# A change to a kernel

A Trainium2 kernel in raw Bass. Each change is traced through the code before it is run; then its result is given, and at the end why.

## The inputs

The reference program's inputs, by name, type and shape:

~~~text
x: float32 [3125, 256]
src: int32 [50000]
dst: int32 [50000]
L0_gnn_W: float32 [256, 256]
L0_gnn_b: float32 [256]
L1_gnn_Wq: float32 [256, 256]
L1_gnn_bq: float32 [256]
L1_gnn_Wk: float32 [256, 256]
L1_gnn_bk: float32 [256]
L1_gnn_Wv: float32 [256, 256]
L1_gnn_bv: float32 [256]
L1_gnn_Wskip: float32 [256, 256]
L1_gnn_bskip: float32 [256]
L1_gnn_Wgate: float32 [1, 768]
L1_gnn_bgate: float32 [1]
L1_gnn_ln_w: float32 [256]
L1_gnn_ln_b: float32 [256]
L1_gnn_prelu_a: float32 []
L2_gnn_weight: float32 [256, 256]
L2_gnn_attn_l: float32 [4, 64]
L2_gnn_attn_r: float32 [4, 64]
L3_gnn_W1: float32 [256, 256]
L3_gnn_b1: float32 [256]
L3_gnn_W2: float32 [256, 256]
L3_gnn_b2: float32 [256]
~~~

## The kernel

This version passes the check below. Parts that the changes do not touch are left out, as marked.

~~~python
from contextlib import ExitStack
import concourse.bass as bass
from concourse import mybir
F32 = mybir.dt.float32
BF16 = mybir.dt.bfloat16
I32 = mybir.dt.int32
ALU = mybir.AluOpType
ACT = mybir.ActivationFunctionType
X_AXIS = mybir.AxisListType.X
P = 128
N = 3125
E = 50000
D = 256
H = 4
HD = D // H
NT = 26
USED = -(-N // P)
TAIL = N - (USED - 1) * P
ROWS = 392
FULL_ROWS = E // P
PAD_ROW = ROWS - 1
PAD_DST = 1 << 20
NW = 416
WG = 104
GRP = 8
RING = 2 * GRP
ITER = NW // RING
AW = D + 2 * H
BIG = 1.0e30
EPS = 1e-5
NPAIR = NT // 2
TABLES = 4
SW = D + 1
def gnn_kernel(nc, x, edges, edges_t, w_all, w_l2, bias, attn, wgate, scalars, out):
    ctx = ExitStack()
    with ctx:
        def sb(name, shape, dt=F32):
            return ctx.enter_context(nc.sbuf_tensor(name, shape, dt))
        def sem(name):
            return ctx.enter_context(nc.semaphore(name))
        def table(name, width):
            return nc.dram_tensor(name, [NT * P, width], F32).ap()
        y0_table = table("y0_table", D)
        q_table = table("q_table", D)
        v_table = table("v_table", D)
        l2_table = table("l2_table", AW)
        al_table = table("al_table", H)
        sums = [nc.dram_tensor(f"sums{n}", [NT * P + P, SW], F32).ap() for n in range(TABLES)]
        edge_rows = nc.dram_tensor("edge_rows", [ROWS, 2 * P], I32).ap()
        src_rows = nc.dram_tensor("src_rows", [NW, P], F32).ap()
        feat = sb("feat", [P, NT, D])
        acc = [sb(f"acc{n}", [P, NT, AW]) for n in range(2)]
        aux = sb("aux", [P, NT, D])
        ring = sb("ring", [P, RING, D + H])
        mask = sb("mask", [P, 2, GRP, P])
        maskT = sb("maskT", [P, GRP, P])
        pairs = sb("pairs", [P, 2 * GRP * P])
        w_sb = sb("w_sb", [P, 2, 7 * D])
        w2_sb = sb("w2_sb", [P, 2, AW])
        bias_bc = sb("bias_bc", [P, 9 * D])
        wgate_bc = sb("wgate_bc", [P, 3 * D])
        scal_bc = sb("scal_bc", [P, 2])
        stage = sb("stage", [P, 2, D])
        xT = sb("xT", [P, 2, 2, P])
        ident = sb("ident", [P, P])
        ones = sb("ones", [P, P])
# ... lines 67 to 91 left out
        dsq = sb("dsq", [P, NT])
        dinv = sb("dinv", [P, NT])
# ... lines 94 to 101 left out
        mv = sb("mv", [P, NT, 2])
        sd = sb("sd", [P, NT])
        rstd = sb("rstd", [P, NT])
        small = sb("small", [P, 4, NT])
        ral = sb("ral", [P, NT, H])
        alpha = sb("alpha", [P, NT, H])
        den4 = sb("den4", [P, NT, H])
        eps_col = sb("eps_col", [P, 1])
# ... lines 110 to 113 left out
        spare_row = sb("spare_row", [P, 1])
        def within(tensor, at, shape, dt=F32):
            words = 1
            for n in shape[1:]:
                words *= n
            flat = tensor[:] if len(tensor.shape) == 2 else tensor[:].rearrange("p t f -> p (t f)")
            flat = flat[0:shape[0], at:at + words]
            flat = flat if dt == F32 else flat.bitcast(dt)
            names = "xyz"[:len(shape) - 1]
            sizes = dict(zip(names, shape[1:]))
            sizes.pop(names[0])
            return flat.rearrange(f"p ({' '.join(names)}) -> p {' '.join(names)}", **sizes) if len(names) > 1 else flat
        NB = NW // 32
# ... lines 127 to 178 left out
        ps = ctx.enter_context(nc.psum_tensor("ps", [P, 8, 512], F32))
        ps_flat = ps[:].rearrange("p b c -> p (b c)")
        in_edges, in_x, in_w = sem("in_edges"), sem("in_x"), sem("in_w")
        rows_got, l2_got, out_stored = sem("rows_got"), sem("l2_got"), sem("out_stored")
        y0_stored, qv_stored, l2_stored, rows_stored = (sem("y0_stored"), sem("qv_stored"),
                                                      sem("l2_stored"), sem("rows_stored"))
        zeros_ready, cleared = sem("zeros_ready"), sem("cleared")
        row_in = [sem(f"row_in{n}") for n in range(2)]
        summed_in = [sem(f"summed_in{n}") for n in range(TABLES)]
# ... lines 188 to 193 left out
        var_ready, rooted, feat_ready = sem("var_ready"), sem("rooted"), sem("feat_ready")
        logit_ready, gate_ready = sem("logit_ready"), sem("gate_ready")
        l2_logits, l2_exps = sem("l2_logits"), sem("l2_exps")
        y0_ready, qv_ready, ks_ready = sem("y0_ready"), sem("qv_ready"), sem("ks_ready")
        l2_ready, y3_ready, out_ready = sem("l2_ready"), sem("y3_ready"), sem("out_ready")
        dinv_ready = sem("dinv_ready")
        runs_cleared, in_runs, falls_ready = sem("runs_cleared"), sem("in_runs"), sem("falls_ready")
# ... lines 201 to 212 left out
        staged = sem("staged")
        turned = sem("turned")
        xT_ready = sem("xT_ready")
        projected = sem("projected")
        evacuated = sem("evacuated")
        block_turned, block_out = sem("block_turned"), sem("block_out")
        AGG0, SCORE, ATT, SPREAD = range(4)
        mask_ready = [sem(f"mask_ready{n}") for n in range(4)]
        summed = {n: sem(f"summed{n}") for n in (AGG0, ATT)}
        added = {n: sem(f"added{n}") for n in (AGG0, ATT)}
        maskT_full = {n: sem(f"maskT_full{n}") for n in (SCORE, SPREAD)}
        maskT_ready = {n: sem(f"maskT_ready{n}") for n in (SCORE, SPREAD)}
        prod_ready = sem("prod_ready")
        k_ready, scored = sem("k_ready"), sem("scored")
        ev_ready = sem("ev_ready")
        same_made, idx_steps = sem("same_made"), sem("idx_steps")
        same_ready, dup_full, idx_ready = sem("same_ready"), sem("dup_full"), sem("idx_ready")
        row_full, row_out, group_in = sem("row_full"), sem("row_out"), sem("group_in")
        chunk_used, tri_ready, srcf_ready = sem("chunk_used"), sem("tri_ready"), sem("srcf_ready")
        XW, QV, K, SKIP, L2P, L3P = range(6)
        NGRP = NW // GRP
        GATHERS = [AGG0, SCORE, ATT]
        HALF = NT // 2
        def part(n):
            return acc[n // 2][:, (n % 2) * HALF:(n % 2 + 1) * HALF, :]
        block = ctx.enter_context(nc.Block())
        @block.sync
        def _(sp):
# ... lines 241 to 257 left out
            def store(table_ap, src, done):
                sp.dma_start(table_ap.rearrange("(t p) f -> p t f", p=P), src).then_inc(done, 16)
# ... lines 260 to 267 left out
                def load_row(row):
                    sp.dma_start(row_i, edges[row, :].rearrange("r e -> (r e)").partition_broadcast(P)
                                 ).then_inc(row_loaded, 16)
# ... lines 271 to 275 left out
            sp.wait_ge(rowsf_ready, 1)
            sp.dma_start(src_rows.rearrange("(g p) e -> p g e", p=WG), rows_f[:, :, 0:P]).then_inc(rows_stored, 16)
            sp.wait_ge(y0_ready, HALF + 1)
            store(y0_table, aux[:], y0_stored)
            sp.wait_ge(qv_ready, 1)
            store(q_table, acc[0][:, :, 0:D], qv_stored)
            store(v_table, acc[1][:, :, 0:D], qv_stored)
            sp.wait_ge(l2_ready, 1)
            store(l2_table, acc[0][:], l2_stored)
            with nc.allow_non_contiguous_dma(reason="16 bytes of each node, once"):
                store(al_table, acc[0][:, :, D + H:AW], l2_stored)
            def load_sources(start_row, half):
                sp.dma_start(src_row[:, half, :, :].rearrange("p w e -> p (w e)"),
                             src_rows[start_row, :].rearrange("w e -> (w e)").partition_broadcast(P)
                             ).then_inc(row_in[half], 16)
            sp.wait_ge(srcf_ready, 1)
            sp.wait_ge(rows_stored, 16)
            load_sources(slice(0, GRP), 0)
            load_sources(slice(GRP, 2 * GRP), 1)
# ... lines 295 to 318 left out
        def _(pool):
# ... lines 320 to 346 left out
                def put_edges(n):
                    pool.sem_inc(pool_steps, 1)
                    pool.indirect_dma_start(out=edge_rows.rearrange("r (e s) -> (r e) s", s=2), in_=pair_i[0:n, :],
                                            out_offset=bass.IndirectOffsetOnAxis(ap=rank_i[0:n, :], axis=0),
                                            in_offset=None).then_inc(edge_put, 16)
# ... lines 352 to 363 left out
            def gathers(loop, table_ap, free, per_group, later):
                before = GATHERS.index(loop) * NGRP
                with pool.Fori(0, ITER) as i:
                    for half in range(2):
                        pool.wait_ge(free, i * (2 * per_group) + (half * per_group + later))
                        pool.sem_inc(pool_steps, 1)
                        pool.tensor_copy(idx_stage[:, half, :],
                                         srcT[:, bass.ds(i * RING + half * GRP, GRP)]).then_inc(idx_staged, 1)
                        pool.wait_ge(idx_staged, i * 2 + (before + half + 1))
                        pool.sem_inc(pool_steps, 1)
                        for j in range(GRP):
                            slot = half * GRP + j
                            pool.indirect_dma_start(
                                out=ring[:, slot, 0:D], out_offset=None, in_=table_ap,
                                in_offset=bass.IndirectOffsetOnAxis(ap=idx_stage[:, half, j:j + 1], axis=0),
                            ).then_inc(got[slot], 16)
            pool.wait_ge(y0_stored, 16)
            gathers(AGG0, y0_table, summed[AGG0], GRP, GRP)
            pool.wait_ge(qv_stored, 32)
            gathers(SCORE, q_table, scored, 4, 0)
            pool.wait_ge(scored, 4 + NW // 2)
            gathers(ATT, v_table, summed[ATT], GRP, GRP)
            pool.wait_ge(l2_stored, 32)
            for t in range(USED):
                pool.indirect_dma_start(out=acc[1][:, t, :], out_offset=None, in_=l2_table,
# ... lines 389 to 415 left out
        def _(act):
            act.wait_ge(const_ready, 9)
            def turn_nodes(proj, features):
                base = proj * NT
                act.wait_ge(feat_ready, features)
                with act.Fori(0, NPAIR) as i:
                    for a in range(2):
                        nc.scalar.copy(stage[:, a, :], feat[:, bass.ds(i * 2 + a, 1), :]
                                       .rearrange("p a b -> p (a b)")).then_inc(staged, 1)
                    for a in range(2):
                        act.wait_ge(turned, i * 2 + (base + a + 1))
                        act.wait_ge(projected, i * 2 + (base + a + 1))
                        nc.scalar.copy(xT[:, a, :, :].rearrange("p k n -> p (k n)"),
                                       ps[:, a, 0:2 * P]).then_inc(xT_ready, 1)
            def blocks_out(first, dst):
                for g in range(NB):
                    act.wait_ge(block_turned, first + g + 1)
                    src = ps[:, (first + g) % 2, 0:P]
                    if len(dst(g).shape) == 3:
                        src = src.rearrange("p (w h) -> p w h", h=H)
                    nc.scalar.copy(dst(g), src).then_inc(block_out, 1)
            def root(n):
                act.wait_ge(var_ready, n)
                nc.scalar.activation(sd[:], mv[:, :, 1], ACT.Sqrt, bias=eps_col[:, 0:1]).then_inc(rooted, 1)
            act.sem_inc(evacuated, 2)
            act.wait_ge(in_x, 32)
            with act.Fori(0, NPAIR) as i:
# ... lines 443 to 445 left out
                for a in range(2):
                    act.wait_ge(turned, i * 2 + (a + 1))
                    act.wait_ge(projected, i * 2 + (a + 1))
                    nc.scalar.copy(xT[:, a, :, :].rearrange("p k n -> p (k n)"),
                                   ps[:, a, 0:2 * P]).then_inc(xT_ready, 1)
                for a in range(2):
                    act.wait_ge(projected, i * 2 + (a + 3))
                    nc.scalar.copy(aux[:, bass.ds(i * 2 + a, 1), :].rearrange("p a b -> p (a b)"),
                                   ps[:, 2 + a, 0:D]).then_inc(evacuated, 1)
            act.wait_ge(deg_ready, 1)
            nc.scalar.activation(dsq[:], deg[:], ACT.Sqrt, bias=ones[:, 0:1]).then_inc(deg_rooted, 1)
            act.wait_ge(dinv_ready, 1)
            act.wait_ge(evacuated, 2 + NT)
            for t in range(HALF, NT):
                nc.scalar.mul(aux[:, t, :], aux[:, t, :], dinv[:, t:t + 1]).then_inc(y0_ready, 1)
            blocks_out(0, lambda g: turnedT[:, g, :])
            root(1)
            turn_nodes(QV, 1)
            turn_nodes(K, 1)
            act.sem_inc(maskT_ready[SCORE], 2)
            with act.Fori(0, NGRP) as g:
                for half in range(2):
                    act.wait_ge(maskT_full[SCORE], g * 2 + (half + 1))
                    act.wait_ge(k_ready, g * 4 + 4)
                    nc.scalar.copy(maskT[:, half * 4:half * 4 + 4, :].rearrange("p a b -> p (a b)"),
                                   ps[:, half, :]).then_inc(maskT_ready[SCORE], 1)
            blocks_out(NB, lambda g: turnedT[:, g, :])
            act.wait_ge(less_m, 1)
            nc.scalar.activation(turnedT, turnedT, ACT.Exp, scale=HD ** -0.5).then_inc(exps_ready, 1)
            blocks_out(2 * NB, lambda g: score[:, g * 32:g * 32 + 32, :])
            with act.Fori(0, NT) as t:
                nc.scalar.copy(stage[:, 0, :], feat[:, bass.ds(t, 1), :]
                               .rearrange("p a b -> p (a b)")).then_inc(staged, 1)
                act.wait_ge(turned, t + (SKIP * NT + 1))
                nc.scalar.copy(xT[:, 0, :, :].rearrange("p k n -> p (k n)"),
                               ps[:, 0, 0:2 * P]).then_inc(xT_ready, 1)
                act.wait_ge(projected, t + (SKIP * NT + 3))
                nc.scalar.copy(aux[:, bass.ds(t, 1), :].rearrange("p a b -> p (a b)"),
                               ps[:, 1, 0:D]).then_inc(evacuated, 1)
            act.wait_ge(logit_ready, 1)
            nc.scalar.activation(small[:, 2, :], small[:, 0, :], ACT.Sigmoid,
                                 bias=scal_bc[:, 1:2]).then_inc(gate_ready, 1)
            root(2)
            root(3)
            turn_nodes(L2P, 2)
            act.wait_ge(l2_logits, 1)
            nc.scalar.activation(alpha[:], ral[:], ACT.Exp).then_inc(l2_exps, 1)
            root(4)
            turn_nodes(L3P, 3)
            act.sem_inc(maskT_ready[SPREAD], 2)
            act.sem_inc(row_out, 4)
            with act.Fori(0, ITER) as i:
                for side in range(2):
                    for half in range(2):
                        act.wait_ge(maskT_full[SPREAD], i * 4 + (side * 2 + half + 1))
                        act.wait_ge(row_full, i * RING + side * GRP)
                        nc.scalar.copy(maskT[:, half * 4:half * 4 + 4, :].rearrange("p a b -> p (a b)"),
                                       ps[:, half, :]).then_inc(maskT_ready[SPREAD], 1)
                    act.wait_ge(group_in, i * 2 + side)
                    for j in range(GRP):
                        act.wait_ge(row_full, i * RING + (side * GRP + j + 1))
                        nc.scalar.copy(ring[:, side * GRP + j, 0:SW], ps[:, 2 + j % 4, 0:SW]).then_inc(row_out, 1)
            root(5)
            root(6)
        @block.tensor
        def _(pe):
            pe.wait_ge(const_ready, 9)
            pe.wait_ge(ones_ready, 1)
            pe.sem_inc(projected, 2)
            def project(proj, w, c0, n):
                base = proj * NT
                with pe.Fori(0, NPAIR) as i:
                    for a in range(2):
                        pe.wait_ge(staged, i * 2 + (base + a + 1))
                        pe.transpose(ps[:, a, 0:P], stage[:, a, 0:P], ident[:])
                        pe.transpose(ps[:, a, P:2 * P], stage[:, a, P:2 * P], ident[:]).then_inc(turned, 1)
                    for a in range(2):
                        pe.wait_ge(xT_ready, i * 2 + (base + a + 1))
                        pe.wait_ge(evacuated, i * 2 + (base + a + 1))
                        pe.matmul(ps[:, 2 + a, 0:n], xT[:, a, 0, :], w[:, 0, c0:c0 + n], start=True, stop=False)
                        pe.matmul(ps[:, 2 + a, 0:n], xT[:, a, 1, :], w[:, 1, c0:c0 + n],
                                  start=False, stop=True).then_inc(projected, 1)
            def turn_blocks(first, src):
                for g in range(NB):
                    if first + g >= 2:
                        pe.wait_ge(block_out, first + g - 1)
                    pe.transpose(ps[:, (first + g) % 2, 0:P], src(g), ident[:]).then_inc(block_turned, 1)
            def spread_ends(n):
                pe.wait_ge(ends_ready, n)
                for side in range(2):
                    mm = pe.matmul(ps[:, 2 + side, 0:NW], same_head[:],
                                   ends[:, side, :, :].rearrange("p b n -> p (b n)"), start=True, stop=True)
                mm.then_inc(ends_spread, 1)
            def aggregate(loop, banks, width, beside=None):
                before = GATHERS.index(loop) * ITER * 16
                pe.sem_inc(summed[loop], RING)
                with pe.Fori(0, ITER) as i:
                    for half in range(2):
                        pe.wait_ge(mask_ready[loop], i * 2 + (half + 1))
                        for j in range(GRP):
                            slot = half * GRP + j
                            if loop == ATT:
                                pe.wait_ge(ev_ready, i * GRP + (half * 4 + j // 2 + 1))
                            else:
                                pe.wait_ge(got[slot], i * 16 + (before + 16))
                            pe.wait_ge(added[loop], i * RING + (slot + 1))
                            pe.matmul(ps[:, 8 - banks + j % banks, 0:width], mask[:, half, j, :],
                                      ring[:, slot, 0:width],
                                      start=True, stop=True).then_inc(summed[loop], 1)
                            if beside and j % 2 == 1:
                                beside(i, half * 4 + j // 2)
            def turn_masks(loop, i, half):
                pe.wait_ge(mask_ready[loop], i * 2 + (half + 1))
                pe.wait_ge(maskT_ready[loop], i * 4 + (2 * half + 2))
                for j in range(GRP):
                    tr = pe.transpose(ps[:, j // 4, (j % 4) * P:(j % 4 + 1) * P], mask[:, half, j, :], ident[:])
                    if j % 4 == 3:
                        tr.then_inc(maskT_full[loop], 1)
                pe.wait_ge(maskT_ready[loop], i * 4 + (2 * half + 4))
            pe.matmul(ps[:, 7, 0:NT], zero_b, zero_b[:, 0:NT], start=True, stop=False, skip_group_check=True)
            def count(i, group):
                pe.wait_ge(place_ready, i * 4 + (group + 1))
                for j in range(GRP):
                    mm = pe.matmul(ps[:, 7, 0:NT], at_place[:, group, j, :],
                                   in_tile[:, bass.ds(i * (4 * GRP) + group * GRP + j, 1), :]
                                   .rearrange("p a b -> p (a b)"),
                                   start=False, stop=False, skip_group_check=True)
                mm.then_inc(counted, 1)
# ... lines 574 to 603 left out
                def look_up(n):
                    pe.matmul(ps[0:n, 4, 0:NT], place_hotT[:, 0:n], next_rank, start=True, stop=True)
                    pe.matmul(ps[:, 5, 0:NT], place_hot[0:n, :], tile_hot[0:n, :], start=True,
                              stop=True).then_inc(looked_up, 1)
# ... lines 608 to 621 left out
            tr.then_inc(rowsT_ready, 1)
            pe.wait_ge(evacuated, 2 + NT)
            pe.wait_ge(keys_ready, 1)
            turn_blocks(0, lambda g: key4[:, g * 32:g * 32 + 32, :].rearrange("p a b -> p (a b)"))
            spread_ends(1)
            pe.wait_ge(y0_stored, 16)
            pe.wait_ge(starts_ready, 1)
            aggregate(AGG0, 8, D)
            pe.wait_ge(added[AGG0], 8 + NW)
            project(QV, w_sb, D, 2 * D)
            project(K, w_sb, 3 * D, D)
            pe.wait_ge(ks_ready, 1)
            pe.sem_inc(k_ready, 4)
            tile_regs = [pe.alloc_register(f"k_tile{j}") for j in range(GRP)]
            with pe.Fori(0, ITER) as i:
                for half in range(2):
# ... lines 638 to 640 left out
                    for j in range(GRP):
# ... lines 642 to 645 left out
                                       start=True, stop=True)
                        if j % 2 == 1:
                            mm.then_inc(k_ready, 1)
            pe.wait_ge(scored, 4 + NW // 2)
            turn_blocks(NB, lambda g: score[:, g * 32:g * 32 + 32, :].rearrange("p a b -> p (a b)"))
            spread_ends(2)
            pe.wait_ge(block_out, 2 * NB)
            pe.wait_ge(exps_ready, 1)
            turn_blocks(2 * NB, lambda g: turnedT[:, g, :])
            def skip(t, step):
                if step == 0:
                    pe.wait_ge(staged, t + (SKIP * NT + 1))
                    pe.wait_ge(xT_ready, t + SKIP * NT)
                    pe.transpose(ps[:, 0, 0:P], stage[:, 0, 0:P], ident[:])
                    pe.transpose(ps[:, 0, P:2 * P], stage[:, 0, P:2 * P], ident[:]).then_inc(turned, 1)
                elif step == 4:
                    pe.wait_ge(xT_ready, t + (SKIP * NT + 1))
                    pe.wait_ge(evacuated, t + (SKIP * NT + 2))
                    pe.matmul(ps[:, 1, 0:D], xT[:, 0, 0, :], w_sb[:, 0, 4 * D:5 * D], start=True, stop=False)
                    pe.matmul(ps[:, 1, 0:D], xT[:, 0, 1, :], w_sb[:, 1, 4 * D:5 * D], start=False, stop=False)
                    pe.matmul(ps[:, 1, 0:D], ones[0:1, :], bias_bc[0:1, 4 * D:5 * D], start=False,
                              stop=True).then_inc(projected, 1)
            aggregate(ATT, 4, D + H, skip)
            pe.wait_ge(added[ATT], 4 + NW)
            project(L2P, w2_sb, 0, AW)
            project(L3P, w_sb, 5 * D, 2 * D)
            pe.wait_ge(y3_ready, 1)
            with pe.Fori(0, ITER) as i:
                for half in range(2):
# ... lines 675 to 677 left out
                    pe.wait_ge(same_ready, i * 2 + (half + 1))
                    pe.wait_ge(maskT_ready[SPREAD], i * 4 + (2 * half + 2))
                    for j in range(GRP):
                        mm = pe.matmul(ps[:, j // 4, (j % 4) * P:(j % 4 + 1) * P], mask[:, half, j, :],
# ... lines 682 to 695 left out
        def _(v):
            chain = [0]
            def link(ins):
                chain[0] += 1
                ins.then_inc(dve_seq, 1)
                v.wait_ge(dve_seq, chain[0])
            def bias(n, count=1):
                return bias_bc[:, n * D:(n + count) * D]
            def over_tiles(row, tiles=NT):
                return row.unsqueeze(1).to_broadcast([P, tiles, row.shape[-1]])
# ... lines 706 to 746 left out
            with v.If_ne(unsorted, 0):
                sort_step = sem("sort_step")
                made = [0]
                def then(ins, j=None):
                    made[0] += 1
                    ins.then_inc(sort_step, 1)
                    v.wait_ge(sort_step, made[0] if j is None else j * STEPS + made[0])
# ... lines 754 to 757 left out
                STEPS = 9
# ... lines 759 to 826 left out
            def evacuate(proj, write):
                base = proj * NT
                with v.Fori(0, NPAIR) as i:
                    for a in range(2):
                        v.wait_ge(projected, i * 2 + (base + a + 3))
                        write(a, lambda t: t[:, bass.ds(i * 2 + a, 1), :].rearrange("p a b -> p (a b)")
                              ).then_inc(evacuated, 1)
                v.wait_ge(evacuated, 2 + base + NT)
# ... lines 835 to 843 left out
            def make_mask(loop, slot, at):
                shape3 = [P, GRP, P]
                return v.tensor_tensor(mask[:, slot, :, :], iota_d[:].unsqueeze(1).to_broadcast(shape3),
                                       dstl[:, at].unsqueeze(2).to_broadcast(shape3),
                                       ALU.is_equal).then_inc(mask_ready[loop], 1)
            def mask_loop(loop, slot_free, per_group, later, group):
                make_mask(loop, 0, slice(0, GRP))
                with v.Fori(0, ITER) as i:
                    for half in range(2):
                        v.wait_ge(slot_free, i * (2 * per_group) + (half * per_group + later))
                        make_mask(loop, 1 - half, bass.ds(i * RING + (half + 1) * GRP, GRP))
                        if group:
                            group(i, half)
            def per_node(col, width=D):
                return col.unsqueeze(2).to_broadcast([P, NT, width])
# ... lines 859 to 875 left out
            def spread_ends(rows, n):
                for side, e in enumerate((0, P - 1)):
                    ins = v.tensor_tensor(ends[:, side, :, :], lane[:].unsqueeze(1).to_broadcast([P, NB, 32]),
                                          rows[:, :, e].unsqueeze(2).to_broadcast([P, NB, 32]), ALU.mult)
                ins.then_inc(ends_ready, 1)
                v.wait_ge(ends_spread, n)
            first, last = ps[:, 2, 0:NW], ps[:, 3, 0:NW]
# ... lines 883 to 889 left out
            link(v.tensor_tensor(one_seg[:], one_seg[:], last, ALU.not_equal))
            link(v.tensor_scalar(one_seg[:], one_seg[:], -BIG, None, ALU.mult))
            v.sem_inc(starts_ready, 1)
            link(v.memset(acc[1][:], 0.0))
            tile_regs = [v.alloc_register(f"add_tile{j}") for j in range(GRP)]
            def add_group(loop, i, half, width, full, free, bank):
                v.load(tile_regs, tile_i[0:1, bass.ds(i * RING + half * GRP, GRP)])
                for j in range(GRP):
                    t = v.snap(tile_regs[j], min_val=0, max_val=NT - 1)
                    n = half * GRP + j
                    v.wait_ge(summed[loop], i * RING + (full + n + 1))
                    v.wait_ge(added[loop], i * RING + (free + n - 1))
                    into = acc[j % 2][:, bass.ds(t, 1), 0:width].rearrange("p a b -> p (a b)")
                    v.tensor_tensor(into, into, ps[:, bank(j), 0:width], ALU.add).then_inc(added[loop], 1)
            def aggregate(loop):
                v.sem_inc(added[loop], 8)
                mask_loop(loop, summed[loop], GRP, 2 * GRP,
                          lambda i, half: add_group(loop, i, half, D, RING, 8, lambda j: j))
                v.wait_ge(added[loop], 8 + NW)
            norms = [0]
            def layernorm(src, dst, tiles=NT):
                norms[0] += 1
                for t in range(tiles):
                    ins = v.bn_stats(stats[:, t, :], src[:, t, :])
                link(ins)
                for t in range(tiles):
                    ins = v.bn_aggr(mv[:, t, :], stats[:, t, :])
                link(ins)
                v.sem_inc(var_ready, 1)
                v.wait_ge(rooted, norms[0])
                link(v.reciprocal(rstd[:], sd[:]))
                for t in range(tiles):
                    ins = v.tensor_scalar(dst[:, t, :], src[:, t, :], mv[:, t, 0:1], rstd[:, t:t + 1],
                                          ALU.subtract, ALU.mult)
                link(ins)
            a0, a1 = acc[0][:, :, 0:D], acc[1][:, :, 0:D]
            v.wait_ge(y0_stored, 16)
            aggregate(AGG0)
            link(v.tensor_tensor(a0, a0, a1, ALU.add))
            link(v.tensor_tensor(a0, a0, per_node(dinv[:]), ALU.mult))
            link(v.tensor_tensor(a0, a0, over_tiles(bias(0)), ALU.add))
            link(v.scalar_tensor_tensor(out=a0, in0=a0, scalar=0.0, in1=feat[:], op0=ALU.max, op1=ALU.add))
            layernorm(a0, feat[:])
            v.sem_inc(feat_ready, 1)
            def pair_out(first, second, n):
                def write(a, at):
                    v.tensor_tensor(at(first), ps[:, 2 + a, 0:D], bias(n), ALU.add)
                    return v.tensor_tensor(at(second), ps[:, 2 + a, D:2 * D], bias(n + 1), ALU.add)
                return write
            evacuate(QV, pair_out(a0, a1, 1))
            v.sem_inc(qv_ready, 1)
            evacuate(K, lambda a, at: v.tensor_tensor(at(aux), ps[:, 2 + a, 0:D], bias(3), ALU.add))
            v.sem_inc(ks_ready, 1)
            def scores(i, half):
                for q in range(4):
                    slot = half * GRP + 2 * q
                    for n in range(2):
                        v.wait_ge(got[slot + n], i * 16 + (ITER * 16 + 16))
                    v.wait_ge(k_ready, i * 8 + (4 + half * 4 + q + 1))
                    v.wait_ge(scored, i * 8 + (half * 4 + q + 3))
                    chain_at = i * 8 + (half * 4 + q + 1)
                    v.tensor_tensor(prod[:, q % 2, :].rearrange("p (a b) -> p a b", a=2),
                                    ps[:, 2 + q, :].rearrange("p (a b) -> p a b", a=2),
                                    ring[:, slot:slot + 2, 0:D],
                                    ALU.mult).then_inc(prod_ready, 1)
                    v.wait_ge(prod_ready, chain_at)
                    v.tensor_reduce(score[:, bass.ds(i * RING + slot, 2), :].rearrange("p a h -> p (a h)"),
                                    prod[:, q % 2, :].rearrange("p (g d) -> p g d", d=HD), X_AXIS,
                                    ALU.add).then_inc(scored, 1)
            v.sem_inc(scored, 4)
            mask_loop(SCORE, maskT_full[SCORE], 2, 0, scores)
            v.wait_ge(scored, 4 + NW // 2)
            v.wait_ge(qv_stored, 32)
            v.wait_ge(block_out, 2 * NB)
            flat = lambda t: t.rearrange("p g e -> p (g e)")
            def row_maxima(values):
                link(v.tensor_tensor_scan(flat(runT), starts[:, 0:NB * P], flat(values), -BIG, ALU.add, ALU.max))
                link(v.tensor_tensor_scan(flat(runT)[:, ::-1], starts[:, 1:][:, ::-1], flat(runT)[:, ::-1], -BIG,
                                          ALU.add, ALU.max))
# ... lines 969 to 1070 left out
            def l3_out(a, at):
                v.tensor_copy(at(acc0_features), ps[:, 2 + a, 0:D])
                return v.tensor_tensor(at(aux), ps[:, 2 + a, D:2 * D], bias(7), ALU.add)
# ... lines 1074 to 1081 left out
            def make_same(side, at):
                v.tensor_tensor(same, src_row[:, side, :, :], srcf[:, at].unsqueeze(2).to_broadcast(shape3),
                                ALU.is_equal).then_inc(same_made, 1)
# ... lines 1085 to 1122 left out
def kernel(**inputs):
# ... lines 1124 to 1135 left out
    bias = np.concatenate([f[n] for n in ("L0_gnn_b", "L1_gnn_bq", "L1_gnn_bv", "L1_gnn_bk", "L1_gnn_bskip",
                                          "L1_gnn_ln_w", "L1_gnn_ln_b", "L3_gnn_b1", "L3_gnn_b2")])
# ... lines 1138 to 1146 left out
    aps = [nc.dram_tensor(k, a.shape, mybir.dt.from_np(a.dtype), kind="ExternalInput").ap()
           for k, a in arrays.items()]
    out = nc.dram_tensor("out", (N, D), F32, kind="ExternalOutput").ap()
# ... lines 1150 to 1152 left out
~~~

## The check

Each version is built for the chip and then run in the instruction-level simulator with its race detector on. The run must end, and the outputs must be finite and agree with the reference within bounds. A version can fail by a data race, a semaphore race, a deadlock, NaN or inf, wrong values, a read of memory that it has not written, or a refusal by the build. The simulator fills memory that was never written with NaN and refuses most reads of bytes that still belong to an earlier tile. The race detector takes semaphore waits and drains, with what follows from them, as order. Queue order serves between TensorE's matmuls and transposes, except in the row-tile case below; on another engine it does not order a compute instruction's write after an earlier compute instruction's read, whatever the distance. It also counts as data races, when nothing orders them, two engines on one PSUM bank and 32-partition quadrant, reads included; two matmuls from different row tiles of one tiling mode into one bank and quadrant; and two Pool instructions in which different Q7 cores both read or both write the same 16 partitions, the cores being counted from each operand's start partition. A wait on an engine's compute instruction covers its earlier compute instructions. Most reads of SBUF or PSUM bytes last written under another tensor's name are refused, padding included.

## Change 1, to the kernel above

~~~diff
--- before.py
+++ after.py
@@ -31,6 +31,20 @@
 NPAIR = NT // 2
 TABLES = 4
 SW = D + 1
+def ds(at, count):
+    return slice(at, at + count) if isinstance(at, int) else bass.ds(at, count)
+def pipeline(engine, steps):
+    lead, lag = max(a for a, _ in steps), min(a for a, _ in steps)
+    def peeled(rounds):
+        for i in rounds:
+            for ahead, step in steps:
+                if 0 <= i + ahead < NPAIR:
+                    step(i + ahead)
+    peeled(range(-lead, -lag))
+    with engine.Fori(0, NPAIR - lead + lag) as i:
+        for ahead, step in steps:
+            step(i + (ahead - lag))
+    peeled(range(NPAIR - lead, NPAIR - lag))
 def gnn_kernel(nc, x, edges, edges_t, w_all, w_l2, bias, attn, wgate, scalars, out):
     ctx = ExitStack()
     with ctx:
@@ -102,6 +116,10 @@
         mv = sb("mv", [P, NT, 2])
         sd = sb("sd", [P, NT])
         rstd = sb("rstd", [P, NT])
+        less_mean = sb("less_mean", [P, NT])
+        feature_sums = sb("feature_sums", [P, 2])
+        square_sums = sb("square_sums", [P, 2])
+        shift = sb("shift", [P, NT])
         small = sb("small", [P, 4, NT])
         ral = sb("ral", [P, NT, H])
         alpha = sb("alpha", [P, NT, H])
@@ -180,8 +198,8 @@
         ps_flat = ps[:].rearrange("p b c -> p (b c)")
         in_edges, in_x, in_w = sem("in_edges"), sem("in_x"), sem("in_w")
         rows_got, l2_got, out_stored = sem("rows_got"), sem("l2_got"), sem("out_stored")
-        y0_stored, qv_stored, l2_stored, rows_stored = (sem("y0_stored"), sem("qv_stored"),
-                                                      sem("l2_stored"), sem("rows_stored"))
+        y0_stored, q_stored, v_stored = sem("y0_stored"), sem("q_stored"), sem("v_stored")
+        l2_stored, rows_stored = sem("l2_stored"), sem("rows_stored")
         zeros_ready, cleared = sem("zeros_ready"), sem("cleared")
         row_in = [sem(f"row_in{n}") for n in range(2)]
         summed_in = [sem(f"summed_in{n}") for n in range(TABLES)]
@@ -194,7 +212,7 @@
         var_ready, rooted, feat_ready = sem("var_ready"), sem("rooted"), sem("feat_ready")
         logit_ready, gate_ready = sem("logit_ready"), sem("gate_ready")
         l2_logits, l2_exps = sem("l2_logits"), sem("l2_exps")
-        y0_ready, qv_ready, ks_ready = sem("y0_ready"), sem("qv_ready"), sem("ks_ready")
+        y0_ready = sem("y0_ready")
         l2_ready, y3_ready, out_ready = sem("l2_ready"), sem("y3_ready"), sem("out_ready")
         dinv_ready = sem("dinv_ready")
         runs_cleared, in_runs, falls_ready = sem("runs_cleared"), sem("in_runs"), sem("falls_ready")
@@ -215,6 +233,9 @@
         xT_ready = sem("xT_ready")
         projected = sem("projected")
         evacuated = sem("evacuated")
+        merged, relued, summed_up = sem("merged"), sem("relued"), sem("summed_up")
+        mean_made, squared, sd_made = sem("mean_made"), sem("squared"), sem("sd_made")
+        rstd_made, scale_made, kept = sem("rstd_made"), sem("scale_made"), sem("kept")
         block_turned, block_out = sem("block_turned"), sem("block_out")
         AGG0, SCORE, ATT, SPREAD = range(4)
         mask_ready = [sem(f"mask_ready{n}") for n in range(4)]
@@ -229,10 +250,15 @@
         same_ready, dup_full, idx_ready = sem("same_ready"), sem("dup_full"), sem("idx_ready")
         row_full, row_out, group_in = sem("row_full"), sem("row_out"), sem("group_in")
         chunk_used, tri_ready, srcf_ready = sem("chunk_used"), sem("tri_ready"), sem("srcf_ready")
-        XW, QV, K, SKIP, L2P, L3P = range(6)
+        XW, Q, K, V, SKIP, L2P, L3P = range(7)
         NGRP = NW // GRP
         GATHERS = [AGG0, SCORE, ATT]
+        squares = within(pairs, 2 * D, [P, 2, D])
         HALF = NT // 2
+        def one(t, tile):
+            return t[:, ds(tile, 1), 0:D].rearrange("p a b -> p (a b)")
+        def two(t, p, width=D):
+            return t[:, ds(p * 2, 2), 0:width]
         def part(n):
             return acc[n // 2][:, (n % 2) * HALF:(n % 2 + 1) * HALF, :]
         block = ctx.enter_context(nc.Block())
@@ -277,9 +303,14 @@
             sp.dma_start(src_rows.rearrange("(g p) e -> p g e", p=WG), rows_f[:, :, 0:P]).then_inc(rows_stored, 16)
             sp.wait_ge(y0_ready, HALF + 1)
             store(y0_table, aux[:], y0_stored)
-            sp.wait_ge(qv_ready, 1)
-            store(q_table, acc[0][:, :, 0:D], qv_stored)
-            store(v_table, acc[1][:, :, 0:D], qv_stored)
+            with sp.Fori(0, NPAIR) as p:
+                sp.wait_ge(evacuated, p * 2 + (Q * NT + 4))
+                sp.dma_start(q_table.rearrange("(t p) f -> p t f", p=P)[:, bass.ds(p * 2, 2), :],
+                             acc[0][:, bass.ds(p * 2, 2), 0:D]).then_inc(q_stored, 16)
+            with sp.Fori(0, NT) as t:
+                sp.wait_ge(evacuated, t + (V * NT + 3))
+                sp.dma_start(v_table.rearrange("(t p) f -> p t f", p=P)[:, bass.ds(t, 1), :],
+                             acc[1][:, bass.ds(t, 1), 0:D]).then_inc(v_stored, 16)
             sp.wait_ge(l2_ready, 1)
             store(l2_table, acc[0][:], l2_stored)
             with nc.allow_non_contiguous_dma(reason="16 bytes of each node, once"):
@@ -379,9 +410,15 @@
                             ).then_inc(got[slot], 16)
             pool.wait_ge(y0_stored, 16)
             gathers(AGG0, y0_table, summed[AGG0], GRP, GRP)
-            pool.wait_ge(qv_stored, 32)
+            with pool.Fori(0, NPAIR) as p:
+                for a in range(2):
+                    pool.wait_ge(staged, p * 2 + (Q * NT + a + 1))
+                    pool.tensor_copy(feat[:, bass.ds(p * 2 + a, 1), :].rearrange("p a b -> p (a b)"),
+                                     stage[:, a, :]).then_inc(kept, 1)
+            pool.wait_ge(q_stored, 16 * NPAIR)
             gathers(SCORE, q_table, scored, 4, 0)
             pool.wait_ge(scored, 4 + NW // 2)
+            pool.wait_ge(v_stored, 16 * NT)
             gathers(ATT, v_table, summed[ATT], GRP, GRP)
             pool.wait_ge(l2_stored, 32)
             for t in range(USED):
@@ -417,7 +454,10 @@
             act.wait_ge(const_ready, 9)
             def turn_nodes(proj, features):
                 base = proj * NT
-                act.wait_ge(feat_ready, features)
+                if features:
+                    act.wait_ge(feat_ready, features)
+                else:
+                    act.wait_ge(kept, NT)
                 with act.Fori(0, NPAIR) as i:
                     for a in range(2):
                         nc.scalar.copy(stage[:, a, :], feat[:, bass.ds(i * 2 + a, 1), :]
@@ -459,39 +499,77 @@
             for t in range(HALF, NT):
                 nc.scalar.mul(aux[:, t, :], aux[:, t, :], dinv[:, t:t + 1]).then_inc(y0_ready, 1)
             blocks_out(0, lambda g: turnedT[:, g, :])
-            root(1)
-            turn_nodes(QV, 1)
-            turn_nodes(K, 1)
+            def deviation(u, src):
+                def step(p):
+                    act.wait_ge(mean_made, p + (u * NPAIR + 1))
+                    act.wait_ge(sd_made, p + u * NPAIR)
+                    for a in range(2):
+                        ins = nc.scalar.activation(squares[:, a, :], one(src, p * 2 + a), ACT.Square,
+                                                   bias=less_mean[:, ds(p * 2 + a, 1)],
+                                                   accum_out=square_sums[:, a:a + 1])
+                    ins.then_inc(squared, 1)
+                    act.wait_ge(squared, p + (u * NPAIR + 1))
+                    nc.scalar.activation(sd[:, ds(p * 2, 2)], square_sums[:], ACT.Sqrt, scale=1.0 / D,
+                                         bias=eps_col[:, 0:1]).then_inc(sd_made, 1)
+                return step
+            def normalise_to_stage(u, proj, src):
+                def step(p):
+                    act.wait_ge(scale_made, p + (u * NPAIR + 1))
+                    for a in range(2):
+                        act.wait_ge(turned, p * 2 + (proj * NT + a - 1))
+                        nc.scalar.activation(stage[:, a, :], one(src, p * 2 + a), ACT.Identity,
+                                             scale=rstd[:, ds(p * 2 + a, 1)],
+                                             bias=shift[:, ds(p * 2 + a, 1)]).then_inc(staged, 1)
+                return step
+            def turned_out(proj):
+                def step(p):
+                    for a in range(2):
+                        act.wait_ge(turned, p * 2 + (proj * NT + a + 1))
+                        act.wait_ge(projected, p * 2 + (proj * NT + a + 1))
+                        nc.scalar.copy(xT[:, a, :, :].rearrange("p k n -> p (k n)"),
+                                       ps[:, a, 0:2 * P]).then_inc(xT_ready, 1)
+                return step
+            pipeline(act, [(1, deviation(0, acc[0])), (0, normalise_to_stage(0, Q, acc[0])),
+                           (-1, turned_out(Q))])
+            turn_nodes(K, 0)
             act.sem_inc(maskT_ready[SCORE], 2)
-            with act.Fori(0, NGRP) as g:
-                for half in range(2):
-                    act.wait_ge(maskT_full[SCORE], g * 2 + (half + 1))
-                    act.wait_ge(k_ready, g * 4 + 4)
-                    nc.scalar.copy(maskT[:, half * 4:half * 4 + 4, :].rearrange("p a b -> p (a b)"),
-                                   ps[:, half, :]).then_inc(maskT_ready[SCORE], 1)
+            with act.Fori(0, ITER) as i:
+                for side in range(2):
+                    for half in range(2):
+                        act.wait_ge(maskT_full[SCORE], i * 4 + (side * 2 + half + 1))
+                        act.wait_ge(k_ready, i * 8 + (side * 4 + 4))
+                        nc.scalar.copy(maskT[:, half * 4:half * 4 + 4, :].rearrange("p a b -> p (a b)"),
+                                       ps[:, half, :]).then_inc(maskT_ready[SCORE], 1)
+                    if side == 0:
+                        nc.scalar.copy(stage[:, 0, :], one(feat, i)).then_inc(staged, 1)
+                    else:
+                        act.wait_ge(turned, i + (V * NT + 1))
+                        nc.scalar.copy(xT[:, 0, :, :].rearrange("p k n -> p (k n)"),
+                                       ps[:, 6, 0:2 * P]).then_inc(xT_ready, 1)
+                        act.wait_ge(projected, i + (V * NT + 3))
+                        nc.scalar.copy(one(acc[1], i), ps[:, 7, 0:D]).then_inc(evacuated, 1)
+            act.wait_ge(v_stored, 16 * NT)
             blocks_out(NB, lambda g: turnedT[:, g, :])
             act.wait_ge(less_m, 1)
             nc.scalar.activation(turnedT, turnedT, ACT.Exp, scale=HD ** -0.5).then_inc(exps_ready, 1)
             blocks_out(2 * NB, lambda g: score[:, g * 32:g * 32 + 32, :])
             with act.Fori(0, NT) as t:
-                nc.scalar.copy(stage[:, 0, :], feat[:, bass.ds(t, 1), :]
-                               .rearrange("p a b -> p (a b)")).then_inc(staged, 1)
+                nc.scalar.copy(stage[:, 0, :], one(feat, t)).then_inc(staged, 1)
                 act.wait_ge(turned, t + (SKIP * NT + 1))
                 nc.scalar.copy(xT[:, 0, :, :].rearrange("p k n -> p (k n)"),
                                ps[:, 0, 0:2 * P]).then_inc(xT_ready, 1)
                 act.wait_ge(projected, t + (SKIP * NT + 3))
-                nc.scalar.copy(aux[:, bass.ds(t, 1), :].rearrange("p a b -> p (a b)"),
-                               ps[:, 1, 0:D]).then_inc(evacuated, 1)
+                nc.scalar.copy(one(aux, t), ps[:, 1, 0:D]).then_inc(evacuated, 1)
             act.wait_ge(logit_ready, 1)
             nc.scalar.activation(small[:, 2, :], small[:, 0, :], ACT.Sigmoid,
                                  bias=scal_bc[:, 1:2]).then_inc(gate_ready, 1)
+            root(1)
             root(2)
-            root(3)
-            turn_nodes(L2P, 2)
+            turn_nodes(L2P, 1)
             act.wait_ge(l2_logits, 1)
             nc.scalar.activation(alpha[:], ral[:], ACT.Exp).then_inc(l2_exps, 1)
-            root(4)
-            turn_nodes(L3P, 3)
+            root(3)
+            turn_nodes(L3P, 2)
             act.sem_inc(maskT_ready[SPREAD], 2)
             act.sem_inc(row_out, 4)
             with act.Fori(0, ITER) as i:
@@ -505,8 +583,8 @@
                     for j in range(GRP):
                         act.wait_ge(row_full, i * RING + (side * GRP + j + 1))
                         nc.scalar.copy(ring[:, side * GRP + j, 0:SW], ps[:, 2 + j % 4, 0:SW]).then_inc(row_out, 1)
+            root(4)
             root(5)
-            root(6)
         @block.tensor
         def _(pe):
             pe.wait_ge(const_ready, 9)
@@ -628,9 +706,40 @@
             pe.wait_ge(starts_ready, 1)
             aggregate(AGG0, 8, D)
             pe.wait_ge(added[AGG0], 8 + NW)
-            project(QV, w_sb, D, 2 * D)
+            def turn(proj):
+                def step(p):
+                    for a in range(2):
+                        pe.wait_ge(staged, p * 2 + (proj * NT + a + 1))
+                        pe.wait_ge(xT_ready, p * 2 + (proj * NT + a - 1))
+                        pe.transpose(ps[:, a, 0:P], stage[:, a, 0:P], ident[:])
+                        pe.transpose(ps[:, a, P:2 * P], stage[:, a, P:2 * P], ident[:]).then_inc(turned, 1)
+                return step
+            def product(proj, w, c0, n):
+                def step(p):
+                    for a in range(2):
+                        pe.wait_ge(xT_ready, p * 2 + (proj * NT + a + 1))
+                        pe.wait_ge(evacuated, p * 2 + (proj * NT + a + 1))
+                        pe.matmul(ps[:, 2 + a, 0:n], xT[:, a, 0, :], w[:, 0, c0:c0 + n], start=True, stop=False)
+                        pe.matmul(ps[:, 2 + a, 0:n], xT[:, a, 1, :], w[:, 1, c0:c0 + n],
+                                  start=False, stop=True).then_inc(projected, 1)
+                return step
+            pipeline(pe, [(0, turn(Q)), (-1, product(Q, w_sb, D, D))])
             project(K, w_sb, 3 * D, D)
-            pe.wait_ge(ks_ready, 1)
+            def beside(proj, c0, its_bias, t, half, bank):
+                if half == 0:
+                    pe.wait_ge(staged, t + (proj * NT + 1))
+                    pe.wait_ge(xT_ready, t + proj * NT)
+                    pe.transpose(ps[:, bank, 0:P], stage[:, 0, 0:P], ident[:])
+                    pe.transpose(ps[:, bank, P:2 * P], stage[:, 0, P:2 * P], ident[:]).then_inc(turned, 1)
+                else:
+                    pe.wait_ge(xT_ready, t + (proj * NT + 1))
+                    pe.wait_ge(evacuated, t + (proj * NT + 2))
+                    to = ps[:, bank + 1, 0:D]
+                    pe.matmul(to, xT[:, 0, 0, :], w_sb[:, 0, c0:c0 + D], start=True, stop=False)
+                    pe.matmul(to, xT[:, 0, 1, :], w_sb[:, 1, c0:c0 + D], start=False, stop=False)
+                    pe.matmul(to, ones[0:1, :], bias_bc[0:1, its_bias * D:(its_bias + 1) * D], start=False,
+                              stop=True).then_inc(projected, 1)
+            pe.wait_ge(evacuated, 2 + (K + 1) * NT)
             pe.sem_inc(k_ready, 4)
             tile_regs = [pe.alloc_register(f"k_tile{j}") for j in range(GRP)]
             with pe.Fori(0, ITER) as i:
@@ -646,6 +755,7 @@
                                        start=True, stop=True)
                         if j % 2 == 1:
                             mm.then_inc(k_ready, 1)
+                    beside(V, 2 * D, 2, i, half, 6)
             pe.wait_ge(scored, 4 + NW // 2)
             turn_blocks(NB, lambda g: score[:, g * 32:g * 32 + 32, :].rearrange("p a b -> p (a b)"))
             spread_ends(2)
@@ -653,18 +763,8 @@
             pe.wait_ge(exps_ready, 1)
             turn_blocks(2 * NB, lambda g: turnedT[:, g, :])
             def skip(t, step):
-                if step == 0:
-                    pe.wait_ge(staged, t + (SKIP * NT + 1))
-                    pe.wait_ge(xT_ready, t + SKIP * NT)
-                    pe.transpose(ps[:, 0, 0:P], stage[:, 0, 0:P], ident[:])
-                    pe.transpose(ps[:, 0, P:2 * P], stage[:, 0, P:2 * P], ident[:]).then_inc(turned, 1)
-                elif step == 4:
-                    pe.wait_ge(xT_ready, t + (SKIP * NT + 1))
-                    pe.wait_ge(evacuated, t + (SKIP * NT + 2))
-                    pe.matmul(ps[:, 1, 0:D], xT[:, 0, 0, :], w_sb[:, 0, 4 * D:5 * D], start=True, stop=False)
-                    pe.matmul(ps[:, 1, 0:D], xT[:, 0, 1, :], w_sb[:, 1, 4 * D:5 * D], start=False, stop=False)
-                    pe.matmul(ps[:, 1, 0:D], ones[0:1, :], bias_bc[0:1, 4 * D:5 * D], start=False,
-                              stop=True).then_inc(projected, 1)
+                if step % 4 == 0:
+                    beside(SKIP, 4 * D, 4, t, step // 4, 0)
             aggregate(ATT, 4, D + H, skip)
             pe.wait_ge(added[ATT], 4 + NW)
             project(L2P, w2_sb, 0, AW)
@@ -890,7 +990,7 @@
             link(v.tensor_tensor(one_seg[:], one_seg[:], last, ALU.not_equal))
             link(v.tensor_scalar(one_seg[:], one_seg[:], -BIG, None, ALU.mult))
             v.sem_inc(starts_ready, 1)
-            link(v.memset(acc[1][:], 0.0))
+            link(v.tensor_tensor(acc[1][:, :, 0:D], over_tiles(bias(0)), per_node(dsq[:]), ALU.mult))
             tile_regs = [v.alloc_register(f"add_tile{j}") for j in range(GRP)]
             def add_group(loop, i, half, width, full, free, bank):
                 v.load(tile_regs, tile_i[0:1, bass.ds(i * RING + half * GRP, GRP)])
@@ -925,21 +1025,45 @@
             a0, a1 = acc[0][:, :, 0:D], acc[1][:, :, 0:D]
             v.wait_ge(y0_stored, 16)
             aggregate(AGG0)
-            link(v.tensor_tensor(a0, a0, a1, ALU.add))
-            link(v.tensor_tensor(a0, a0, per_node(dinv[:]), ALU.mult))
-            link(v.tensor_tensor(a0, a0, over_tiles(bias(0)), ALU.add))
-            link(v.scalar_tensor_tensor(out=a0, in0=a0, scalar=0.0, in1=feat[:], op0=ALU.max, op1=ALU.add))
-            layernorm(a0, feat[:])
-            v.sem_inc(feat_ready, 1)
-            def pair_out(first, second, n):
-                def write(a, at):
-                    v.tensor_tensor(at(first), ps[:, 2 + a, 0:D], bias(n), ALU.add)
-                    return v.tensor_tensor(at(second), ps[:, 2 + a, D:2 * D], bias(n + 1), ALU.add)
-                return write
-            evacuate(QV, pair_out(a0, a1, 1))
-            v.sem_inc(qv_ready, 1)
+            def merge(p):
+                v.tensor_tensor(two(acc[0], p), two(acc[0], p), two(acc[1], p), ALU.add).then_inc(merged, 1)
+            def negated_mean(u):
+                def step(p):
+                    v.wait_ge(summed_up, p + (u * NPAIR + 1))
+                    v.tensor_scalar(less_mean[:, ds(p * 2, 2)], feature_sums[:], -1.0 / D, None,
+                                    ALU.mult).then_inc(mean_made, 1)
+                return step
+            def scale(u):
+                def step(p):
+                    v.wait_ge(sd_made, p + (u * NPAIR + 1))
+                    v.reciprocal(rstd[:, ds(p * 2, 2)], sd[:, ds(p * 2, 2)]).then_inc(rstd_made, 1)
+                    v.wait_ge(rstd_made, p + (u * NPAIR + 1))
+                    v.scalar_tensor_tensor(out=shift[:, ds(p * 2, 2)], in0=less_mean[:, ds(p * 2, 2)], scalar=1.0,
+                                           in1=rstd[:, ds(p * 2, 2)], op0=ALU.mult,
+                                           op1=ALU.mult).then_inc(scale_made, 1)
+                return step
+            def residual(p):
+                v.wait_ge(relued, p + 1)
+                for a in range(2):
+                    t = p * 2 + a
+                    ins = v.scalar_tensor_tensor(out=one(acc[0], t), in0=one(acc[0], t), scalar=1.0,
+                                                 in1=one(feat, t), op0=ALU.mult, op1=ALU.add,
+                                                 accum_out=feature_sums[:, a:a + 1])
+                ins.then_inc(summed_up, 1)
+            def relu_scaled(p):
+                v.wait_ge(merged, p + 1)
+                for a in range(2):
+                    ins = v.tensor_scalar(one(acc[0], p * 2 + a), one(acc[0], p * 2 + a),
+                                          dinv[:, ds(p * 2 + a, 1)], 0.0, ALU.mult, ALU.max)
+                ins.then_inc(relued, 1)
+            def q_out(p):
+                for a in range(2):
+                    v.wait_ge(projected, p * 2 + (Q * NT + a + 3))
+                    v.tensor_tensor(one(acc[0], p * 2 + a), ps[:, 2 + a, 0:D], bias(1),
+                                    ALU.add).then_inc(evacuated, 1)
+            pipeline(v, [(2, merge), (2, relu_scaled), (1, residual), (1, negated_mean(0)), (0, scale(0)), (-2, q_out)])
+            v.wait_ge(evacuated, 2 + (Q + 1) * NT)
             evacuate(K, lambda a, at: v.tensor_tensor(at(aux), ps[:, 2 + a, 0:D], bias(3), ALU.add))
-            v.sem_inc(ks_ready, 1)
             def scores(i, half):
                 for q in range(4):
                     slot = half * GRP + 2 * q
@@ -959,7 +1083,7 @@
             v.sem_inc(scored, 4)
             mask_loop(SCORE, maskT_full[SCORE], 2, 0, scores)
             v.wait_ge(scored, 4 + NW // 2)
-            v.wait_ge(qv_stored, 32)
+            v.wait_ge(v_stored, 16 * NT)
             v.wait_ge(block_out, 2 * NB)
             flat = lambda t: t.rearrange("p g e -> p (g e)")
             def row_maxima(values):
~~~

### Trace

1. The diff in order.
- New helpers: `ds`, and `pipeline`, which peels rounds around a `Fori`.
- New SBUF: `less_mean` and `shift` [P,26], `feature_sums` and `square_sums` [P,2]. Growth is 224 bytes of data per partition.
- Semaphores: `q_stored` and `v_stored` replace `qv_stored`; `qv_ready` and `ks_ready` go; `merged`, `relued`, `summed_up`, `mean_made`, `squared`, `sd_made`, `rstd_made`, `scale_made`, `kept` are added.
- Projections become XW, Q, K, V, SKIP, L2P, L3P = 0..6. `squares` is a view of `pairs`, words 512 to 1023.
- SP: stores q per pair and v per tile, on `evacuated`.
- Pool: copies `stage` into `feat` after the AGG0 gathers, incrementing `kept`; waits on the new store semaphores.
- ACT: pipelined deviation, normalise into `stage`, and copy to `xT`; the score loop also carries the V projection (banks 6, 7); `root` counts shift by one.
- PE: pipelined `turn`/`product` for Q; `beside` for V and SKIP.
- DVE: `acc[1]` starts from bias times `dsq`; pipelined merge, relu, residual, mean, scale, q_out.

2. Pipeline bounds. On DVE lead = 2, lag = -2. The first peel covers rounds -2..1, the `Fori` has 13 - 4 = 9 trips standing for rounds 2..10 (`i + (ahead - lag)`), and the last peel covers 11..14. `merge` gets pairs 0..12, `q_out` gets 0..12. ACT has lead 1, lag -1: peel -1..0, 11 trips for 1..11, peel 12..13. PE has lead 0, lag -1: peel 0, 12 trips, peel 13. All pairs are visited once.

3. Can the pipelines deadlock? DVE round i ends with `q_out(i-2)`, needing PE `product(i-2)` in PE round i-1. That follows `turn(i-1)`, which needs `staged` from ACT round i-1, which needs `scale_made` i, given in DVE round i-1. `product(i-2)` needs `turned_out(i-2)`, also ACT round i-1, whose `deviation(i)` needs `mean_made` i+1 from DVE round i-1. Every wait of DVE on ACT or PE, and of ACT on PE, points to an earlier round, and the others at most to the same round, so no cycle.

4. Counts for Q. `projected` holds 2+26 before Q. `q_out(0)`, a=0 waits 26+3 = 29, the first Q product. `turned_out` p=0 waits `projected` 27; p=1, a=0 waits 29, so the old `xT` slot 0 has been read. `turn` p=1, a=0 waits `xT_ready` 27, so bank 0 was copied out. SP p=0 waits `evacuated` 30 = 2+26+2, and p=12 waits 54 = 2+52. These agree.

5. Does `feature_sums` suffer a write after an unordered read on DVE? `negated_mean(p)` reads it, `residual(p+1)` writes it. In round 0 `merge(2)` is issued after `negated_mean(0)`, and `v.wait_ge(merged, p + 1)` in `relu_scaled(2)` waits on it before `residual(1)`; a wait on that instruction covers earlier ones. In the last peel, round 11 has no merge, but in round 10 `scale(10)` issues the reciprocal after `negated_mean(11)` and waits `rstd_made` 11 before `residual(12)`. Ordered on every trip.

6. `square_sums` and `squares`: `deviation(p+1)` overwrites after `act.wait_ge(sd_made, p + u * NPAIR)` shows the square root of pair p complete, and the Sqrt itself follows the wait on `squared`. Both are ordered. Earlier users of `pairs` lie in unprinted lines.

7. The new Pool reads. Pool: `pool.wait_ge(staged, p * 2 + (Q * NT + a + 1))`, then `pool.tensor_copy(feat[...p * 2 + a...], stage[:, a, :]).then_inc(kept, 1)`. Is the `feat` write safe? DVE reads `feat` pair p in `residual(p)`, and `scale(p)` follows it. ACT stages after `scale_made` p+1, so `staged` carries that read. The write side is closed.

8. Is the `stage` read safe? Only two slots exist, a=0,1. Pair 0, slot 0: ACT writes, `staged` becomes 27; Pool copies slot 0 and increments `kept` to 1. Pair 1, slot 0: ACT writes the same [P,256] bytes after these waits: `scale_made` 2 and `turned` 2+(26+0-1) = 27. `turned` 27 comes from PE finishing its transposes of pair 0 slot 0, and says only that PE has read the slot.
Could another wait carry Pool's read? `scale_made` comes from DVE, which waits on `merged`, `relued`, `summed_up`, `sd_made`, `rstd_made` and `projected`, incremented by DVE, ACT and PE. PE waits on `staged`, `xT_ready`, `evacuated`. ACT's other waits in the pipeline are `mean_made`, `sd_made`, `squared`, `turned`, `projected`. None is incremented by Pool after the copy. `kept` is waited on in one place: `act.wait_ge(kept, NT)` in `turn_nodes(K, 0)`, after the whole Q pipeline.

9. The race in numbers: Pool's copy number 2p+a+1 reads `stage[:, a, :]`, and ACT's write for pair p+1 at that slot is unordered with it. This holds for p = 0..11, both slots, 24 times; for p=6, ACT waits `turned` 39 and Pool's copy for `kept` 13 may still be pending. Pair 12 alone is protected, by the later `kept` wait. The engines run unsynchronised except through semaphores, as the Trainium skill's architecture overview says. Pool also first has to get through AGG0's last gather issues, so it may start late; then `feat` would take a later pair's features too. The reverse conflict is a plain read against write between two engines.

10. Remaining places. K: `turn_nodes(K, 0)` waits `kept` 26, so it reads completed `feat`. V in the score loop uses banks 6 and 7, while masks use 0 and 1 and scores 2 to 5, so no bank is shared. PE waits `evacuated` 2+3*26 = 80 before the loop, so DVE's increments and ACT's are separated. V: ACT waits `projected` i+81; SP waits `evacuated` t+81; the counts match. For i, ACT's side 1 waits `turned` i+79, given by `beside` at half 0, before PE's half 1 work needs more than `maskT_ready`; no cycle shows.

11. Arithmetic: `acc[1]` begins at bias times `dsq`, and multiplying the merged sum by `dinv` gives the bias back if `dinv` is 1/`dsq` (its making is unprinted). The relu precedes the residual add, as before. Columns from D on of `acc[1]` lose this zeroing; whether ATT's preparation sets them lies in lines not printed.

12. Weighing: the bounds, counts and DVE reuse close. The `stage` reuse does not: Pool became a second reader and the writer still waits for PE alone. No schedule supplies the order, since no semaphore path exists. It occurs in the first two Q pairs, ahead of anything ATT could show. The forecast is a data race between the Pool copy out of `stage` and ACT's next normalisation into it.

Verdict before the run: it fails with a data race (chance of passing: 4 in 100).

### Result

The version failed with a data race.

~~~text
RaceCondition: Single-core race (core 0)
WRITE(stage) without proper synchronization with prior op READ(stage) which is Pool instruction #489, but this WRITE is only synchronized with Pool instructions through #480.
Prior Instruction I-355 :  PL TensorCopy out=[dt.float32@feat_set:R[Pool_tmp_360][[6656, 128], [1, 256]]] in=[dt.float32@stage_set:[[512, 128], [1, 256]]]  update:S[kept]++1
Current Instruction I-1049 : ACT Activation out=[dt.float32@stage_set:[[512, 128], [1, 256]]] in=[dt.float32@acc0_set:R[Activation_tmp_1041][[6864, 128], [1, 256]], dt.float32@shift_set:R[Activation_tmp_1045][[26, 128], [1, 1]], dt.float32@rstd_set:R[Activation_tmp_1047][[26, 128], [1, 1]], 0] func=ActivationFunctionType.Identity  update:S[staged]++1
~~~

## Trying a fix

Step 8 found this: the message's Pool READ(stage), #489, is the copy that increments `kept`; the ACT Identity write incrementing `staged` is covered only through #480. Before writing pair p, ACT must wait for `kept` 2p, supplied inside `normalise_to_stage`.

~~~diff
--- before.py
+++ after.py
@@ -516,4 +516,5 @@
                 def step(p):
                     act.wait_ge(scale_made, p + (u * NPAIR + 1))
+                    act.wait_ge(kept, p * 2)
                     for a in range(2):
                         act.wait_ge(turned, p * 2 + (proj * NT + a - 1))
~~~

Pool's copies through pair p-1 give `kept` 2p, so both slots are read before ACT rewrites them. Pair 0 waits for zero, as `sd_made` already does. Pool needs only `staged` of the earlier pair and the finished AGG0 gathers, so no cycle arises. The final `kept` wait for NT stays valid. The remaining risk is a hidden fault: the unzeroed columns of `acc[1]` beyond D, or left-out users of `pairs`. A pass is more likely than not. Chance of passing: 80 in 100.

The patched version passed the check.

The run confirms that waiting for `kept` removes the race and deadlocks nowhere in the simulator; the patched version was not run on a chip. The patch cures the fault and keeps the whole change. "ACT must wait for `kept` 2p" is too strong: slot 0 needs only 2p-1, since copy 2p reads slot 1. It gives up that small overlap. The forecast's remaining doubt was about left-out lines.

## Why change 1 failed

The deciding rule is from the Trainium skill's architecture overview: engines run independently, and unsynchronised access to the same memory is a real hazard. In the printed lines before the change PE was the only reader of `stage`, and ACT waited on `turned` for each slot it had staged before it staged into that slot again.

On a chip. A late Pool copy could thus take a later pair's features into `feat` (not run).

The trace in hindsight. The forecast was right, and steps 8 and 9 decided it. One reason in step 9 is false: "Pool also first has to get through AGG0's last gather issues, so it may start late". DVE waits `added` at 8 + 416 before the pipeline, and each AGG0 matmul waits on `got`, so every AGG0 gather has landed before the first Q write of `stage`. Pool can lag only after those gathers, in its copies. Step 11's doubt about the columns of `acc[1]` from D on rested on left-out lines. The patched version keeps this change and passed the check, which settles it for the simulator.

To carry over. When a change adds a second engine as reader of a reused staging buffer, check that the writer waits, directly or through a chain of other waits, for that reader's completion before each reuse of a slot, besides the wait for the first reader.
